# Start-up weight scaling: scale factor of Wq found through TensorE, and the low halves of the layer-1 weights respread over the second pipeline step

A Trainium2 kernel in raw Bass, reviewed for correctness before it was run.

## The reference

~~~python
import numpy as np
import jax
import jax.numpy as jnp
def _softmax(x, axis=-1):
    return jax.nn.softmax(x, axis=axis)
def _gelu(x):
    return jax.nn.gelu(x, approximate=True)
def _silu(x):
    return jax.nn.silu(x)
def _sigmoid(x):
    return jax.nn.sigmoid(x)
def _layernorm(x, axis=-1, eps=1e-5):
    m = jnp.mean(x, axis=axis, keepdims=True)
    v = jnp.var(x, axis=axis, keepdims=True)
    return (x - m) / jnp.sqrt(v + eps)
def _scatter_add(tgt, idx, src, axis=0):
    return tgt.at[idx].add(src)
def _segment_sum(src, seg, n):
    return jax.ops.segment_sum(src, seg, n)
kernel_name = 'mk_adj_preln_d2_adj_768_a32704'
def setup_inputs(seed: int = 0):
    np.random.seed(seed)
    _w = jnp.asarray
    def _rec_inputs():
        import jax
        import jax.numpy as jnp
        _gk = jax.random.key(seed)
        x = -0.0001538 + 1 * jax.random.normal(jax.random.fold_in(_gk, 1), (128, 64, 768), jnp.float32)
        _w = (1.0 + jnp.arange(64, dtype=jnp.float32)) ** -0.5
        _w = _w / _w.mean()
        _pij = jnp.clip(0.125 * _w[:, None] * _w[None, :], 0.0, 1.0)
        _a = jax.random.uniform(jax.random.fold_in(_gk, 2), (128, 64, 64)) < _pij
        _a = jnp.logical_or(_a, jnp.eye(64, dtype=bool))
        adj = _a
        return x, adj
    x, adj = _rec_inputs()
    def _L0_gnn_setup():
        import jax, jax.numpy as jnp
        import numpy as np
        B, S, H = (4, 2048, 768)
        NUM_HEADS = 6
        HEAD_SIZE = H // NUM_HEADS
        NEG = -9000000000000000.0
        def _heads(x):
            b, s, _ = x.shape
            return x.reshape(b, s, NUM_HEADS, HEAD_SIZE).transpose(0, 2, 1, 3)
        key = jax.random.key(seed)
        ks = jax.random.split(key, 10)
        seq_inputs = jax.random.normal(ks[0], (B, S, H), dtype=jnp.float32)
        gm = jax.random.randint(ks[1], (B, S, S), 0, 2) > 0
        graph_mask = gm | jnp.eye(S, dtype=bool)[None]
        sc = 1.0 / np.sqrt(H)
        Wq = jax.random.normal(ks[2], (H, H), dtype=jnp.float32) * sc
        bq = jnp.zeros((H,), dtype=jnp.float32)
        Wk = jax.random.normal(ks[3], (H, H), dtype=jnp.float32) * sc
        bk = jnp.zeros((H,), dtype=jnp.float32)
        Wv = jax.random.normal(ks[4], (H, H), dtype=jnp.float32) * sc
        bv = jnp.zeros((H,), dtype=jnp.float32)
        Wf = jax.random.normal(ks[5], (H, H), dtype=jnp.float32) * sc
        bf = jnp.zeros((H,), dtype=jnp.float32)
        return {'seq_inputs': seq_inputs, 'Wq': Wq, 'bq': bq, 'Wk': Wk, 'bk': bk, 'Wv': Wv, 'bv': bv, 'Wf': Wf, 'bf': bf, 'graph_mask': graph_mask}
    _L0_gnn_all = _L0_gnn_setup()
    _L0_gnn_in = {k: v for k, v in _L0_gnn_all.items() if k in ('Wq', 'bq', 'Wk', 'bk', 'Wv', 'bv', 'Wf', 'bf', )}
    del _L0_gnn_all
    def _L1_gnn_setup():
        import jax, jax.numpy as jnp
        import numpy as np
        ATT_HEAD = 12
        IN_DIM = 768
        OUT_DIM = IN_DIM // ATT_HEAD
        LEAKY_ALPHA = 0.2
        B, N = (8, 512)
        key = jax.random.key(seed)
        ks = jax.random.split(key, 8)
        feat_in = jax.random.normal(ks[0], (B, N, IN_DIM), dtype=jnp.float32)
        adj = jax.random.randint(ks[1], (B, N, N), 0, 2) > 0
        lim_W = float(np.sqrt(6.0 / (IN_DIM + OUT_DIM)))
        W = jax.random.uniform(ks[2], (ATT_HEAD, IN_DIM, OUT_DIM), minval=-lim_W, maxval=lim_W, dtype=jnp.float32)
        b = jnp.zeros((OUT_DIM,), dtype=jnp.float32)
        lim_w = float(np.sqrt(6.0 / (OUT_DIM + 1)))
        w_src = jax.random.uniform(ks[3], (ATT_HEAD, OUT_DIM, 1), minval=-lim_w, maxval=lim_w, dtype=jnp.float32)
        w_dst = jax.random.uniform(ks[4], (ATT_HEAD, OUT_DIM, 1), minval=-lim_w, maxval=lim_w, dtype=jnp.float32)
        std_H = float(np.sqrt(2.0 / (IN_DIM + IN_DIM)))
        H_w = jax.random.normal(ks[5], (IN_DIM, IN_DIM), dtype=jnp.float32) * std_H
        H_b = jax.random.normal(ks[6], (IN_DIM,), dtype=jnp.float32) * 0.01
        return {'feat_in': feat_in, 'adj': adj, 'W': W, 'b': b, 'w_src': w_src, 'w_dst': w_dst, 'H_w': H_w, 'H_b': H_b}
    _L1_gnn_all = _L1_gnn_setup()
    _L1_gnn_in = {k: v for k, v in _L1_gnn_all.items() if k in ('W', 'b', 'w_src', 'w_dst', 'H_w', 'H_b', )}
    del _L1_gnn_all
    return {
        "x": x,
        "adj": adj,
        "L0_gnn_Wq": _L0_gnn_in["Wq"],
        "L0_gnn_bq": _L0_gnn_in["bq"],
        "L0_gnn_Wk": _L0_gnn_in["Wk"],
        "L0_gnn_bk": _L0_gnn_in["bk"],
        "L0_gnn_Wv": _L0_gnn_in["Wv"],
        "L0_gnn_bv": _L0_gnn_in["bv"],
        "L0_gnn_Wf": _L0_gnn_in["Wf"],
        "L0_gnn_bf": _L0_gnn_in["bf"],
        "L1_gnn_W": _L1_gnn_in["W"],
        "L1_gnn_b": _L1_gnn_in["b"],
        "L1_gnn_w_src": _L1_gnn_in["w_src"],
        "L1_gnn_w_dst": _L1_gnn_in["w_dst"],
        "L1_gnn_H_w": _L1_gnn_in["H_w"],
        "L1_gnn_H_b": _L1_gnn_in["H_b"],
    }
def reference(x, adj, L0_gnn_Wq, L0_gnn_bq, L0_gnn_Wk, L0_gnn_bk, L0_gnn_Wv, L0_gnn_bv, L0_gnn_Wf, L0_gnn_bf, L1_gnn_W, L1_gnn_b, L1_gnn_w_src, L1_gnn_w_dst, L1_gnn_H_w, L1_gnn_H_b):
    import jax
    import jax.numpy as jnp
    def _L0_gnn_ref(seq_inputs, Wq, bq, Wk, bk, Wv, bv, Wf, bf, graph_mask):
        import jax, jax.numpy as jnp
        import numpy as np
        B, S, H = (4, 2048, 768)
        NUM_HEADS = 6
        HEAD_SIZE = H // NUM_HEADS
        NEG = -9000000000000000.0
        def _heads(x):
            b, s, _ = x.shape
            return x.reshape(b, s, NUM_HEADS, HEAD_SIZE).transpose(0, 2, 1, 3)
        q = _heads(seq_inputs @ Wq + bq)
        k = _heads(seq_inputs @ Wk + bk)
        v = _heads(seq_inputs @ Wv + bv)
        scores = jnp.einsum('bhqd,bhkd->bhqk', q, k) / np.sqrt(HEAD_SIZE)
        bias = jnp.where(graph_mask, 0.0, NEG)[:, None]
        probs = jax.nn.softmax(scores + bias, axis=-1)
        ctx = jnp.einsum('bhqk,bhkd->bhqd', probs, v)
        ctx = ctx.transpose(0, 2, 1, 3).reshape(seq_inputs.shape[0], seq_inputs.shape[1], H)
        return ctx @ Wf + bf
    def _L1_gnn_ref(feat_in, adj, W, b, w_src, w_dst, H_w, H_b):
        import jax, jax.numpy as jnp
        import numpy as np
        ATT_HEAD = 12
        IN_DIM = 768
        OUT_DIM = IN_DIM // ATT_HEAD
        LEAKY_ALPHA = 0.2
        B, N = (8, 512)
        h = jnp.einsum('bnd,ade->bane', feat_in, W)
        th = jnp.tanh(h)
        attn_src = jnp.einsum('bane,aeo->bano', th, w_src)
        attn_dst = jnp.einsum('bane,aeo->bano', th, w_dst)
        attn = attn_src + jnp.swapaxes(attn_dst, 2, 3)
        attn = jnp.where(attn >= 0, attn, LEAKY_ALPHA * attn)
        mask = ~adj[:, None, :, :]
        attn = jnp.where(mask, jnp.float32(-999.0), attn)
        attn = jax.nn.softmax(attn, axis=-1)
        feat_out = jnp.einsum('banm,bame->bane', attn, h) + b
        feat_out = jnp.swapaxes(feat_out, 1, 2).reshape(feat_in.shape[0], feat_in.shape[1], -1)
        feat_out = jax.nn.elu(feat_out)
        gate = jax.nn.sigmoid(feat_in @ H_w.T + H_b)
        return gate * feat_out + (1.0 - gate) * feat_in
    h = jnp.maximum(_layernorm(x, axis=-1), 0.0)
    x = x + _L0_gnn_ref(h, L0_gnn_Wq, L0_gnn_bq, L0_gnn_Wk, L0_gnn_bk, L0_gnn_Wv, L0_gnn_bv, L0_gnn_Wf, L0_gnn_bf, adj)
    h = jnp.maximum(_layernorm(x, axis=-1), 0.0)
    x = x + _L1_gnn_ref(h, adj, L1_gnn_W, L1_gnn_b, L1_gnn_w_src, L1_gnn_w_dst, L1_gnn_H_w, L1_gnn_H_b)
    return x
_drawn_inputs = setup_inputs
def setup_inputs(seed=0):
    import zlib
    import numpy as np
    out = dict(_drawn_inputs(seed))
    spreads = {'L0_gnn_bq': (0.0, 0.735),
     'L0_gnn_bk': (0.0, 2.0),
     'L0_gnn_bv': (0.0, 0.1),
     'L0_gnn_bf': (0.0, 0.1),
     'L1_gnn_b': (0.0, 0.1)}
    factors = {'L1_gnn_w_src': 10.908, 'L1_gnn_H_b': 38.737}
    for name, (base, spread) in spreads.items():
        noise = np.random.default_rng([zlib.crc32(name.encode()), seed]).standard_normal(out[name].shape)
        drawn = base * np.exp(spread * noise) if base else spread * noise
        out[name] = jnp.asarray(drawn.astype(out[name].dtype))
    for name, factor in factors.items():
        out[name] = (out[name] * factor).astype(out[name].dtype)
    return out
~~~

## The kernel before

This version passed the check below.

Parts that the change does not touch are left out, as marked.

~~~python
from contextlib import ExitStack
import concourse.bass as bass
import numpy as np
from concourse import mybir
F32 = mybir.dt.float32
F16 = mybir.dt.float16
BF16 = mybir.dt.bfloat16
U32 = mybir.dt.uint32
U8 = mybir.dt.uint8
ALU = mybir.AluOpType
ACT = mybir.ActivationFunctionType
AX_X = mybir.AxisListType.X
AX_XY = mybir.AxisListType.XY
MAX_OVER_PARTITIONS = bass.bass_isa.ReduceOp.max
P = 128
T = 2
EPS = 1e-5
NEG_L0 = 9.0e15
NEG_L1 = -999.0
ALPHA = 0.2
DMA = 16
HN = 1024.0
W_TOP = 2.0 ** 13
HV = 2.0 ** -19
VS = 2.0 ** -20
B_TOP = 2.0 ** 13
P_TOP = 2.0 ** 14
EXPONENT = 0x7F800000
TINY = 2.0 ** -100
WQ, WK, WV, WF, WL, WG = range(6)
BY_LARGEST = (WL,)
# ... lines 32 to 46 left out
def build_two_layer_gnn(nc, x, adj, wq, bq, wk, bk, wv, bv, wf, bf, wl, b1, w_src, w_dst, wg, bg, out):
    G, N, C = x.shape
    KT = C // P
# ... lines 50 to 52 left out
    GROUPS = G * N // (P * T)
    INV_SQRT_D = 1.0 / float(np.sqrt(128.0))
# ... lines 55 to 58 left out
    with ExitStack() as ctx:
        def sb(name, shape, dt=F32):
            return ctx.enter_context(nc.sbuf_tensor(name, shape, dt))
        def sem(name):
            return ctx.enter_context(nc.semaphore(name))
        pair_att = [ctx.enter_context(nc.psum_tensor(f"pair_att{t}", [P, 1024], F32)) for t in range(2)]
        pair_prj = [ctx.enter_context(nc.psum_tensor(f"pair_prj{t}", [P, 1024], F32)) for t in range(2)]
# ... lines 66 to 81 left out
        of_graph = sb("of_graph", [P, 2])
        logit_lhs = sb("logit_lhs", [P, T, P], BF16)
        dst_terms = sb("dst_terms", [P, T, 3 * PARTS1], BF16)
        parts = sb("parts", [P, T, 2, PARTS1], BF16)
        rest = sb("rest", [P, T, 2, H1])
        neg_l1 = sb("neg_l1", [P, 1])
        zero = sb("zero", [P, 1])
        to_true = sb("to_true", [P, 1])
        minus_half = sb("minus_half", [P, T])
        w_top = sb("w_top", [P, 6, 2])
        w_all = sb("w_all", [P, 6, 2])
        w_pow = sb("w_pow", [P, 8])
        w_rec = sb("w_rec", [P, 8])
        w_scale = sb("w_scale", [P, 8])
        w_undo = sb("w_undo", [P, 8])
        bv_scale = sb("bv_scale", [P, 2])
        adj_u8 = sb("adj_u8", [P, T, N], U8)
        not_adj = sb("not_adj", [P, T, N], U8)
        bias0 = sb("bias0", [P, T, N])
        bn_out = [sb(f"bn_out{n}", [P, T, 2, 6]) for n in range(2)]
        mean_var = [sb(f"mean_var{n}", [P, T, 2]) for n in range(2)]
        var_eps = [sb(f"var_eps{n}", [P, T]) for n in range(2)]
        rstd = [sb(f"rstd{n}", [P, T]) for n in range(2)]
        shift = [sb(f"shift{n}", [P, T]) for n in range(2)]
        keep_rstd = sb("keep_rstd", [P, T])
# ... lines 107 to 145 left out
        GAPS = H1 + 1
        SPREAD = (GAPS + H1) * N
# ... lines 148 to 170 left out
        LANDED = 2 * T * DMA
# ... lines 172 to 177 left out
        const_made = sem("const_made")
        eye_cleared = sem("eye_cleared")
        eye_made = sem("eye_made")
        rows_marked = sem("rows_marked")
        weight_top = [sem(f"weight_top{m}") for m in range(6)]
        weight_all = sem("weight_all")
        scale_step = sem("scale_step")
        weight_scaled = sem("weight_scaled")
        weight_hi = sem("weight_hi")
        weight_ready = sem("weight_ready")
        wq_hi = sem("wq_hi")
        wq_ready = sem("wq_ready")
        reduce_tried = sem("reduce_tried")
        bv_loaded = sem("bv_loaded")
        bf_loaded = sem("bf_loaded")
        rows_loaded = sem("rows_loaded")
        x1_loaded = sem("x1_loaded")
        adj_loaded = sem("adj_loaded")
        out_stored = sem("out_stored")
        bias0_made = sem("bias0_made")
        not_adj_made = sem("not_adj_made")
        bn_done = [sem(f"bn_done{n}") for n in range(2)]
        mean_done = [sem(f"mean_done{n}") for n in range(2)]
        var_ready = [sem(f"var_ready{n}") for n in range(2)]
        rstd_ready = [sem(f"rstd_ready{n}") for n in range(2)]
# ... lines 203 to 291 left out
        GRAPHS = 2 * DMA
        def made_ready(m, half):
            return 2 * (m - WK) + half + 1
        def chunk(c):
# ... lines 296 to 306 left out
        def _(sp):
# ... lines 308 to 332 left out
            for dst, src in ((src_row, w_src), (dst_row, w_dst)):
                sp.dma_start(dst[:], src.rearrange("a e o -> (a e o)").partition_broadcast(P)).then_inc(const_loaded, DMA)
            sp.wait_ge(weight_ready, made_ready(WK, 1))
            load_weight(WG)
            def transpose_rows(n, part, ht, g):
# ... lines 338 to 345 left out
            def one(i, now, mid, last, nxt):
# ... lines 347 to 352 left out
                if mid:
                    if isinstance(j, int) and j == 0:
                        sp.wait_ge(weight_ready, made_ready(WG, 1))
                    else:
                        after_held(sp, transposes_held, g_psum, 2 * j)
# ... lines 358 to 398 left out
        def _(pe):
            def weight(m, k, part):
                return (w_hi, w_lo)[part][:, m, k, :]
            def project_rows(m, lhs, t, pair, done):
# ... lines 403 to 407 left out
                mm.then_inc(done, 1)
            def project_columns(m, half, pair, done, whole=True):
                for c in range(3):
                    o = (3 * half + c) * P
# ... lines 412 to 431 left out
            def bias_of_values():
                pe.wait_ge(bv_split, 2)
                pe.wait_ge(v_ready, 2)
                pe.wait_ge(weight_ready, made_ready(WF, 1))
                for lo, hi in ((0, 512), (512, C)):
                    for k in range(KT):
                        for n, (a, b) in enumerate(((0, 0), (0, 1), (1, 0))):
                            mm = nc.tensor.matmul(pair_prj[1][:, lo:hi], (bv_hi, bv_lo)[a][:, k, :],
                                                  weight(WF, k, b)[:, lo:hi],
                                                  start=(k == 0 and n == 0), stop=(k == KT - 1 and n == 2))
                mm.then_inc(bv_psum, 1)
            pe.wait_ge(eye_made, 2)
            for t in range(T):
                pe.wait_ge(rows_first, t + 1)
                transpose_rows(t, t_first)
            def one(i, now, mid, last, nxt):
                j, p = i - 1, i - 2
                first = isinstance(i, int) and i == 0
                first_mid = isinstance(i, int) and i == 1
                tail, final = mid and not now, last and not mid
                def project_h(t):
                    pe.wait_ge(ht_landed[1], LANDED * (j + 1))
                    if now:
                        pe.wait_ge(v_ready, 2 * i + t + 1)
                    project_rows(WL, lambda a, k: (ht1_hi, ht1_lo)[a][:, k, t * P:(t + 1) * P], t,
                                 pair_prj[t], h_psum)
                def project_v(t):
                    if first:
                        pe.wait_ge(weight_ready, made_ready(WV, 1))
                    pe.wait_ge(k_ready, 2 * i + t + 1)
                    project_rows(WV, lambda a, k: (ht0_hi, ht0_lo)[a][:, k, t * P:(t + 1) * P], t,
# ... lines 463 to 492 left out
                def project_gate(t):
                    if first_mid:
                        pe.wait_ge(weight_ready, made_ready(WG, 1))
                    pe.wait_ge(h_ready, 2 * j + t + 1)
                    project_rows(WG, lambda a, k: (ht1_hi, ht1_lo)[a][:, k, t * P:(t + 1) * P], t,
# ... lines 498 to 546 left out
                if now:
                    if first:
                        pe.wait_ge(weight_ready, made_ready(WK, 0))
                    pe.wait_ge(q_ready, 2 * i + 1)
                    project_columns(WK, 0, pair_prj[0], k_psum)
                if last:
                    attend(1)
                if now:
                    if first:
                        pe.wait_ge(weight_ready, made_ready(WK, 1))
                    pe.wait_ge(q_ready, 2 * i + 2)
                    project_columns(WK, 1, pair_prj[1], k_psum)
# ... lines 559 to 566 left out
                if mid:
                    if first_mid:
                        pe.wait_ge(weight_ready, made_ready(WL, 1))
                    project_h(0)
                    project_h(1)
# ... lines 572 to 586 left out
        def _(dve):
            made = [0]
            def scale(ins):
                made[0] += 1
                ins.then_inc(scale_step, 1)
                dve.wait_ge(scale_step, made[0])
            def col(tensor, n):
                return tensor[:, n:n + 1]
            def power_of_two(dst, src):
                scale(nc.vector.tensor_scalar(dst.bitcast(U32), src.bitcast(U32), EXPONENT, None, ALU.bitwise_and))
                scale(nc.vector.tensor_scalar(dst, dst, TINY, None, ALU.max))
            def largest(m, half):
                dve.wait_ge(weight_loaded[m][half], DMA)
                nc.vector.tensor_reduce(w_top[:, m, half:half + 1], staging[m][:, :, columns(half)], AX_XY, ALU.max,
                                        apply_absolute_value=True).then_inc(weight_top[m], 1)
            def scale_weight(m):
                dve.wait_ge(weight_all, m + 1)
                scale(nc.vector.tensor_tensor(col(w_pow, m), w_all[:, m, 0:1], w_all[:, m, 1:2],
                                              ALU.max if m in BY_LARGEST else ALU.add))
                power_of_two(col(w_pow, m), col(w_pow, m))
                scale(nc.vector.reciprocal(col(w_rec, m), col(w_pow, m)))
                nc.vector.tensor_scalar(col(w_scale, m), col(w_rec, m), W_TOP, None, ALU.mult).then_inc(weight_scaled, 1)
                undo = 1.0 / W_TOP if m == WF else 1.0 / (W_TOP * HN)
                scale(nc.vector.tensor_scalar(col(w_undo, m), col(w_pow, m), undo, None, ALU.mult))
                if m == WL:
                    scale(nc.vector.tensor_scalar(col(w_undo, 7), col(w_undo, WL), 1.0 / (HV * P_TOP), None, ALU.mult))
            def split_bias_of_values():
                dve.wait_ge(bv_loaded, 2 * DMA)
                scale(nc.vector.tensor_reduce(col(w_pow, 6), bv_row, AX_X, ALU.max, apply_absolute_value=True))
                power_of_two(col(w_pow, 6), col(w_pow, 6))
                scale(nc.vector.reciprocal(col(w_rec, 6), col(w_pow, 6)))
                scale(nc.vector.tensor_scalar(col(bv_scale, 0), col(w_rec, 6), B_TOP, None, ALU.mult))
                scale(nc.vector.tensor_scalar(col(bv_scale, 1), col(w_pow, 6), 1.0 / B_TOP, None, ALU.mult))
# ... lines 620 to 622 left out
                across = bv_col[:].unsqueeze(2).broadcast_to([P, KT, P])
                nc.vector.tensor_scalar(bv_hi, across, col(bv_scale, 0), None, ALU.mult).then_inc(bv_split, 1)
                dve.wait_ge(bv_split, 1)
                nc.vector.scalar_tensor_tensor(bv_lo, across, col(bv_scale, 0), bv_hi, ALU.mult,
                                               ALU.subtract).then_inc(bv_split, 1)
            def low_weight(m, half):
                dve.wait_ge(weight_hi, made_ready(m, half))
                nc.vector.scalar_tensor_tensor(w_lo[:, m, :, columns(half)], staging[m][:, :, columns(half)],
                                               col(w_scale, m), w_hi[:, m, :, columns(half)],
                                               ALU.mult, ALU.subtract).then_inc(weight_ready, 1)
            def low_of_wq(c):
                dve.wait_ge(wq_hi, c + 1)
                nc.vector.scalar_tensor_tensor(w_lo[:, WQ, :, chunk(c)], staging[WQ][:, :, chunk(c)], col(w_scale, WQ),
                                               w_hi[:, WQ, :, chunk(c)], ALU.mult, ALU.subtract).then_inc(wq_ready, 1)
            def moments(n, src, t):
                for c in range(2):
# ... lines 639 to 664 left out
            def biased_columns(half, pair, dst, bias, m, ready):
                nc.vector.scalar_tensor_tensor(
                    dst[:, 3 * half:3 * half + 3, :], pair[:, 0:C].rearrange("p (c n) -> p c n", c=3), col(w_undo, m),
                    bias[:, 3 * half:3 * half + 3].unsqueeze(2).broadcast_to([P, 3, 2 * P]),
                    ALU.mult, ALU.add).then_inc(ready, 1)
            def p1_low(t, g):
                dve.wait_ge(p1_hi_made, 2 * g + t + 1)
# ... lines 672 to 677 left out
            def sum_and_invert(t, g):
                n = 2 * g + t + 1
                dve.wait_ge(exp1_ready, n)
                nc.vector.tensor_reduce(sum1[:, t, :], p1[:, t], AX_X, ALU.add).then_inc(sum1_ready, 1)
                dve.wait_ge(sum1_ready, n)
                nc.vector.reciprocal(rinv1[:, t, :], sum1[:, t, :]).then_inc(rinv1_ready, 1)
# ... lines 684 to 699 left out
            def output_last(t, p):
                s1, s2, s3 = scratch(t, p)
                n = 2 * p + t + 1
                dve.wait_ge(o_exp, n)
                nc.vector.scalar_tensor_tensor(s1, s2, -1.0, s1, ALU.add, ALU.max).then_inc(elu_ready, 1)
                dve.wait_ge(elu_ready, n)
                dve.wait_ge(h_again, n)
                nc.vector.tensor_tensor(s2, s1, s3, ALU.subtract).then_inc(diff_ready, 1)
                dve.wait_ge(diff_ready, n)
                dve.wait_ge(gate_ready, n)
                nc.vector.scalar_tensor_tensor(s2, gate[:, t, :], 1.0, s2, ALU.add, ALU.mult).then_inc(gated, 1)
                dve.wait_ge(gated, n)
                nc.vector.scalar_tensor_tensor(keep[:, t, :], s2, 0.5, keep[:, t, :], ALU.mult, ALU.add)\
                    .then_inc(summed, 1)
            dve.wait_ge(eye_made, 1)
            nc.vector.tensor_copy(ident_bf[:], ident[:]).then_inc(rows_marked, 1)
            nc.vector.tensor_reduce(of_head[:], ident[:, 0:3 * PARTS1].rearrange("p (q a) -> p a q", a=H1), AX_X,
                                    ALU.add).then_inc(rows_marked, 1)
            nc.vector.tensor_reduce(of_graph[:], ident[:, PARTS1:3 * PARTS1].rearrange("p (g q) -> p g q", g=2), AX_X,
                                    ALU.add).then_inc(rows_marked, 1)
            for t in range(T):
                nc.vector.tensor_scalar(dst_terms[:, t, :], ident[:, 0:3 * PARTS1], 0.0, 0.5, ALU.mult, ALU.add)\
                    .then_inc(rows_marked, 1)
            dve.wait_ge(rows_marked, 3 + T)
            nc.vector.tensor_copy(logit_lhs[:].rearrange("p t (g n) -> p t g n", g=2),
                                  of_graph[:].unsqueeze(1).unsqueeze(3).broadcast_to([P, T, 2, N]))\
                .then_inc(rows_marked, 1)
            dve.wait_ge(rows_loaded, DMA)
            variance(0, rows, 0)
            offset(0, 0)
            largest(WQ, 1)
            for t in range(T):
                low_part_transposed(t, 0, ht0_hi, ht0_lo, ht_first_hi, ht_first)
            scale_weight(WQ)
            for c in range(3):
                low_of_wq(c)
            largest(WK, 1)
            low_of_wq(3)
            scale_weight(WK)
            low_of_wq(4)
            low_of_wq(5)
            dve.wait_ge(columns_loaded, 2 * DMA)
            def one(i, now, mid, last, nxt):
                j, p = i - 1, i - 2
                first = isinstance(i, int) and i == 0
                tail, final = mid and not now, last and not mid
                def h_low(t):
# ... lines 747 to 749 left out
                def source_and_target(t):
                    dve.wait_ge(src_prod, 2 * j + t + 1)
                    nc.vector.tensor_reduce(src_dst[:, t, 0, :], heads1(tanh_scratch(t, j)[1]), AX_X, ALU.add).then_inc(src_ready, 1)
                    dve.wait_ge(dst_prod, 2 * j + t + 1)
                    nc.vector.tensor_reduce(src_dst[:, t, 1, :], heads1(tanh_scratch(t, j)[2]), AX_X, ALU.add).then_inc(dst_ready, 1)
                def low_values(t):
                    dve.wait_ge(v_hi_ready, 2 * i + t + 1)
                    nc.vector.scalar_tensor_tensor(vals_lo[:, t, :], pair_prj[t][:, 0:C], VS, vals_hi[:, t, :],
                                                   ALU.mult, ALU.subtract).then_inc(v_ready, 1)
                def scaled_scores():
                    dve.wait_ge(adj_loaded, DMA * (i + 1))
                    nc.vector.tensor_scalar(bias0[:], adj_u8[:], -1.0, NEG_L0, ALU.add, ALU.mult).then_inc(bias0_made, 1)
                    dve.wait_ge(bias0_made, i + 1)
                    for t in range(T):
# ... lines 764 to 770 left out
                def shift0():
                    dve.wait_ge(s_ready, 2 * i + 2)
                    nc.vector.tensor_reduce(max0[:], p0, AX_X, ALU.max).then_inc(max0_ready, 1)
                    dve.wait_ge(max0_ready, i + 1)
                    nc.vector.tensor_tensor(p0, p0, max0[:].unsqueeze(2).broadcast_to(wide), ALU.subtract)\
                        .then_inc(shifted0, 1)
                def normal0():
                    dve.wait_ge(exp0_ready, i + 1)
                    nc.vector.tensor_reduce(sum0[:], p0, AX_X, ALU.add).then_inc(sum0_ready, 1)
                    dve.wait_ge(sum0_ready, i + 1)
                    nc.vector.reciprocal(rinv0[:], sum0[:]).then_inc(rinv0_ready, 1)
# ... lines 782 to 805 left out
                def keep_x1(t):
                    dve.wait_ge(bf_added, 2 * i + t + 1)
                    dve.wait_ge(f_psum, 2 * i + t + 1)
                    nc.vector.scalar_tensor_tensor(x1[:, t, :], pair_prj[t][:, 0:C], col(w_undo, WF), x1[:, t, :],
                                                   ALU.mult, ALU.add).then_inc(x1_ready, 1)
                def gate_argument(t):
                    dve.wait_ge(g_psum, 2 * j + t + 1)
                    nc.vector.scalar_tensor_tensor(gate[:, t, :], pair_prj[t][:, 0:C], col(w_undo, WG), bg_row[:],
                                                   ALU.mult, ALU.add).then_inc(g_ready, 1)
                def split_source_and_target():
                    whole = src_dst[:].rearrange("p t s a -> p (t s) a")
# ... lines 817 to 836 left out
                def mask_and_shift(t):
# ... lines 838 to 844 left out
                    dve.wait_ge(masked1, n)
                    nc.vector.tensor_reduce(max1[:, t, :], p1[:, t], AX_X, ALU.max).then_inc(max1_ready, 1)
                    dve.wait_ge(max1_ready, n)
                    nc.vector.tensor_tensor(p1[:, t], p1[:, t], max1[:, t, :].unsqueeze(2).broadcast_to([P, H1, N]),
                                            ALU.subtract).then_inc(shifted1, 1)
                def fold_bias():
                    dve.wait_ge(bf_loaded, DMA)
                    dve.wait_ge(bv_psum, 1)
                    nc.vector.scalar_tensor_tensor(bf_row[:], pair_prj[1][:, 0:C], col(w_undo, 6), bf_row[:],
                                                   ALU.mult, ALU.add).then_inc(bf_folded, 1)
                if first:
                    dve.wait_ge(q_psum, 1)
# ... lines 857 to 883 left out
                    offset(0, 1)
                    fold_bias()
                    low_part(0, 0, 1)
                    low_part(0, 1, 2)
                    largest(WL, 0)
                    largest(WL, 1)
                    keep_x1(0)
                    scale_weight(WL)
                    keep_x1(1)
                    nc.vector.tensor_scalar(not_adj[:], adj_u8[:], -1.0, 1.0, ALU.mult, ALU.add)\
                        .then_inc(not_adj_made, 1)
                    scale_weight(WG)
                    for half in range(2):
                        low_weight(WL, half)
                    return
                if mid:
                    dve.wait_ge(x1_ready, 2 * j + 2)
                    variance(1, x1, j)
                    offset(1, j)
                if last:
                    p1_low(1, p)
                if now:
                    dve.wait_ge(q_psum, 2 * i + 1)
                    biased_columns(0, pair_prj[0], qt, bq_col, WQ, q_ready)
                if isinstance(i, int) and i == 1:
                    for half in range(2):
                        low_weight(WG, half)
                if last:
                    sum_and_invert(1, p)
                if mid:
                    low_part(1, 0, 2 * j + 1)
                    low_part(1, 1, 2 * j + 2)
                if now:
                    dve.wait_ge(q_psum, 2 * i + 2)
                    biased_columns(1, pair_prj[1], qt, bq_col, WQ, q_ready)
                if last:
                    output_first(0, p)
                    output_min(0, p)
                if now:
                    dve.wait_ge(k_psum, 2 * i + 1)
                    if last:
                        dve.wait_ge(pt1_hi_landed[1], GRAPHS * (p + 1))
                        dve.wait_ge(pt1_lo_landed[1], GRAPHS * (p + 1))
                    biased_columns(0, pair_prj[0], kt, bk_col, WK, k_ready)
                if last:
                    output_last(0, p)
                    output_first(1, p)
                if now:
                    dve.wait_ge(k_psum, 2 * i + 2)
                    biased_columns(1, pair_prj[1], kt, bk_col, WK, k_ready)
                if last:
                    output_min(1, p)
                if nxt:
                    dve.wait_ge(rows_loaded, DMA * (i + 2))
                    variance(0, rows, i + 1)
                if last:
                    output_last(1, p)
                if nxt:
                    offset(0, i + 1)
                if now:
                    low_values(0)
                    scaled_scores()
                    shift0()
# ... lines 947 to 986 left out
        def _(act):
            def magnitudes(m, half):
                act.wait_ge(weight_loaded[m][half], DMA)
                nc.scalar.activation(w_hi[:, m, :, columns(half)], staging[m][:, :, columns(half)], ACT.Abs,
                                     accum_out=w_top[:, m, half:half + 1]).then_inc(weight_top[m], 1)
            def high_weight(m, half):
                act.wait_ge(weight_scaled, m + 1)
                nc.scalar.activation(w_hi[:, m, :, columns(half)], staging[m][:, :, columns(half)], ACT.Copy,
                                     scale=w_scale[:, m:m + 1]).then_inc(weight_hi, 1)
            def relu_of_normal(dst, n, src, t):
                return nc.scalar.activation(dst[:, t, :], src[:, t, :], ACT.Relu, bias=shift[n][:, t:t + 1],
# ... lines 998 to 1003 left out
            def p1_high(t, g):
                act.wait_ge(exp1_ready, 2 * g + t + 1)
                if t == 1:
                    act.wait_ge(p1_lo_made, 2 * g + 1)
                    act.wait_ge(pt1_hi_landed[0], GRAPHS * (g + 1))
                nc.scalar.activation(blocks(e1[0]), p1[:, t], ACT.Copy, scale=P_TOP).then_inc(p1_hi_made, 1)
            def exponentials1(t, g):
                act.wait_ge(shifted1, 2 * g + t + 1)
                nc.scalar.activation(p1[:, t], p1[:, t], ACT.Exp).then_inc(exp1_ready, 1)
            def h_from_kept(t, p):
                after(act, y_ready, 2 * p if is_late(t, p) else 2 * p + t)
                act.wait_ge(kept, p + 1)
                nc.scalar.activation(scratch(t, p)[2], keep[:, t, :], ACT.Relu, bias=keep_shift[:, t:t + 1],
                                     scale=keep_rstd[:, t:t + 1]).then_inc(h_again, 1)
            def output_exp(t, p):
                act.wait_ge(o_min, 2 * p + t + 1)
                nc.scalar.activation(scratch(t, p)[1], scratch(t, p)[1], ACT.Exp).then_inc(o_exp, 1)
            def output_parts(t, p):
                h_from_kept(t, p)
                output_exp(t, p)
            act.wait_ge(const_made, 6)
            nc.scalar.activation(keep_shift[:], minus_half[:], ACT.Abs)
            act.wait_ge(shift_ready[0], 1)
            for t in range(T):
                relu_of_normal(rows, 0, rows, t).then_inc(rows_first, 1)
            magnitudes(WQ, 0)
            for t in range(T):
                act.wait_ge(t_first, t + 1)
                nc.scalar.activation(ht0_hi[:, :, t * P:(t + 1) * P],
                                     pair_prj[t][:, 0:C].rearrange("p (k n) -> p k n", k=KT), ACT.Copy)\
                    .then_inc(ht_first_hi, 1)
            act.wait_ge(weight_scaled, WQ + 1)
            for c in range(KT):
                nc.scalar.activation(w_hi[:, WQ, :, chunk(c)], staging[WQ][:, :, chunk(c)], ACT.Copy,
                                     scale=w_scale[:, WQ:WQ + 1]).then_inc(wq_hi, 1)
                if c == 2:
                    magnitudes(WK, 0)
            high_weight(WK, 0)
            magnitudes(WV, 0)
# ... lines 1043 to 1048 left out
            def one(i, now, mid, last, nxt):
# ... lines 1050 to 1068 left out
                def context_high(t):
                    act.wait_ge(ct_psum, 2 * i + t + 1)
                    nc.scalar.activation(ct_hi[:, t].rearrange("p k n -> p (k n)"), pair_att[t][:, 0:C], ACT.Copy,
                                         scale=1.0 / P_TOP).then_inc(ct_hi_ready, 1)
                def gate_tanh(t):
                    act.wait_ge(g_ready, 2 * j + t + 1)
                    nc.scalar.activation(gate[:, t, :], gate[:, t, :], ACT.Tanh, scale=0.5).then_inc(gate_ready, 1)
                def logit_left():
                    act.wait_ge(lhs_psum, j + 1)
                    nc.scalar.activation(logit_lhs[0:PARTS1].rearrange("p t n -> p (t n)"),
                                         pair_prj[0][0:PARTS1, 0:T * P], ACT.Copy).then_inc(logit_lhs_ready, 1)
                def logits_out(t):
                    act.wait_ge(z_psum, 2 * j + t + 1)
                    nc.scalar.activation(p1[:, t], pair_att[t][:, 0:C].rearrange("p (a n) -> p a n", a=H1), ACT.Copy)\
                        .then_inc(z_ready, 1)
                if last:
                    p1_high(1, p)
                if mid:
                    if isinstance(i, int) and i == 1:
                        act.wait_ge(weight_ready, made_ready(WG, 1))
                    act.wait_ge(shift_ready[1], j + 1)
                    act.wait_ge(ht_landed[0], LANDED * (i if now else GROUPS - 1))
                    normalise(1, x1)
                if last:
                    output_parts(0, p)
                    output_parts(1, p)
                if now and not first:
                    high_values(0)
                if nxt and not first:
                    act.wait_ge(shift_ready[0], i + 2)
                    act.wait_ge(ht_landed[1], LANDED * (j + 1))
                    normalise(0, rows)
                if now:
                    act.wait_ge(s_psum, 2 * i + 2)
                    nc.scalar.activation(gaps(19 * C), zero[:].unsqueeze(2).unsqueeze(3).broadcast_to([P, 2, GAPS, N]),
                                         ACT.Copy).then_inc(p0_gaps, 1)
                    act.wait_ge(shifted0, i + 1)
                    nc.scalar.activation(p0, p0, ACT.Exp).then_inc(exp0_ready, 1)
                    if first:
                        high_values(0)
                    else:
                        high_values(1)
                    act.wait_ge(p0_ready, i + 1)
                    nc.scalar.activation(blocks(e0[0]), p0, ACT.Copy, scale=P_TOP).then_inc(p0_hi_made, 1)
                    if first:
                        high_values(1)
                if mid:
                    h_parts(0)
                    h_parts(1)
                    gate_tanh(0)
                if now:
                    context_high(0)
                    context_high(1)
                if first:
                    act.wait_ge(shift_ready[0], 2)
                    normalise(0, rows)
                    act.wait_ge(weight_ready, made_ready(WF, 1))
                    for half in range(2):
                        magnitudes(WG, half)
# ... lines 1128 to 1142 left out
        def _(pool):
            nc.gpsimd.memset(ident[:], 0.0).then_inc(eye_cleared, 1)
            pool.wait_ge(eye_cleared, 1)
            nc.gpsimd.affine_select(out=ident[:], in_=ident[:], compare_op=ALU.not_equal, fill=1.0, base=0,
                                    pattern=[[-1, P]], channel_multiplier=1).then_inc(eye_made, 1)
            nc.gpsimd.memset(in_graph[:], 0.0).then_inc(eye_cleared, 1)
            nc.gpsimd.memset(neg_l1[:], NEG_L1).then_inc(const_made, 1)
            nc.gpsimd.memset(minus_half[:], -0.5).then_inc(const_made, 1)
            nc.gpsimd.memset(zero[:], 0.0).then_inc(const_made, 1)
            nc.gpsimd.memset(to_true[:], 1.0 / HN).then_inc(const_made, 1)
            pool.wait_ge(eye_cleared, 2)
            for g in range(2):
                pool.wait_ge(const_made, 4 + g)
                nc.gpsimd.memset(in_graph[N * g:N * g + N, g:g + 1], 1.0).then_inc(const_made, 1)
            pool.wait_ge(const_made, 6)
            pool.wait_ge(eye_made, 1)
            nc.gpsimd.tensor_tensor(node_eye[:], ident[:, 0:N], ident[:, N:P], ALU.add).then_inc(eye_made, 1)
            pool.wait_ge(const_made, 6)
            def top_weight(m):
                pool.wait_ge(weight_top[m], 2)
                nc.gpsimd.partition_all_reduce(w_all[:, m], w_top[:, m], P, MAX_OVER_PARTITIONS)\
                    .then_inc(weight_all, 1)
            def power(n, g):
                pool.wait_ge(var_ready[n], g + 1)
                nc.gpsimd.tensor_tensor(rstd[n][:], var_eps[n][:], minus_half[:], ALU.pow).then_inc(rstd_ready[n], 1)
            nc.gpsimd.partition_all_reduce(w_all[:, WQ], minus_half[:], P, MAX_OVER_PARTITIONS).then_inc(reduce_tried, 1)
            power(0, 0)
            pool.wait_ge(reduce_tried, 1)
            for m in (WQ, WK, WV, WF):
                top_weight(m)
            pool.wait_ge(eye_made, 2)
            power(0, 1)
            pool.wait_ge(const_loaded, 4 * DMA)
            def one(i, now, mid, last, nxt):
                j, p = i - 1, i - 2
                first = isinstance(i, int) and i == 0
                tail, final = mid and not now, last and not mid
                def add_bias(t):
                    pool.wait_ge(o_norm, 2 * p + t + 1)
                    o = scratch(t, p)[0].rearrange("p (a n) -> p a n", a=H1)
                    nc.gpsimd.tensor_tensor(o, o, b1_row[:].unsqueeze(1).broadcast_to([P, H1, E1]), ALU.add)\
                        .then_inc(o_biased, 1)
                def add_h(t):
                    pool.wait_ge(summed, 2 * p + t + 1)
                    nc.gpsimd.tensor_tensor(keep[:, t, :], keep[:, t, :], scratch(t, p)[2], ALU.add)\
                        .then_inc(y_ready, 1)
                def keep_copy():
# ... lines 1190 to 1193 left out
                    nc.gpsimd.tensor_tensor(keep_shift[:], shift[1][:], both, ALU.mult)
                    nc.gpsimd.tensor_copy(keep, x1).then_inc(kept, 1)
                def products(t):
                    th, by_src, by_dst = tanh_scratch(t, j)
                    pool.wait_ge(th_ready, 2 * j + t + 1)
                    if tail:
                        pool.wait_ge(y_ready, 2 * p + 1)
                    elif t == 0:
                        after(pool, summed, 2 * p + 2)
                    else:
                        pool.wait_ge(dst_ready, 2 * j + 1)
                    nc.gpsimd.tensor_tensor(by_src, th, src_row[:], ALU.mult).then_inc(src_prod, 1)
                    nc.gpsimd.tensor_tensor(by_dst, th, dst_row[:], ALU.mult).then_inc(dst_prod, 1)
                def target_terms():
                    pool.wait_ge(parts_ready, j + 1)
                    shape = [P, T, 2, PARTS1]
                    nc.gpsimd.tensor_tensor(
# ... lines 1211 to 1233 left out
                if mid:
                    if now:
                        after_held(pool, gaps_held, ct_psum, 2 * i + 2)
                    nc.gpsimd.memset(gaps(past_qt), 0.0).then_inc(p1_gaps, 1)
                if now:
                    pool.wait_ge(x1_loaded, DMA * (i + 1))
                    if first:
                        pool.wait_ge(bf_folded, 1)
                    for t in range(T):
                        nc.gpsimd.tensor_tensor(x1[:, t, :], x1[:, t, :], bf_row[:], ALU.add).then_inc(bf_added, 1)
                if first:
                    top_weight(WL)
                    top_weight(WG)
            steps(pool, one)
_INS = ['x', 'adj', 'L0_gnn_Wq', 'L0_gnn_bq', 'L0_gnn_Wk', 'L0_gnn_bk', 'L0_gnn_Wv', 'L0_gnn_bv', 'L0_gnn_Wf',
        'L0_gnn_bf', 'L1_gnn_W', 'L1_gnn_b', 'L1_gnn_w_src', 'L1_gnn_w_dst', 'L1_gnn_H_w', 'L1_gnn_H_b']
def kernel(**inputs):
# ... lines 1251 to 1259 left out
    args = [nc.dram_tensor(f"in_{n}", arrays[n].shape, mybir.dt.from_np(arrays[n].dtype), kind="ExternalInput").ap()
            for n in _INS]
    out = nc.dram_tensor("out_0", arrays['x'].shape, F32, kind="ExternalOutput").ap()
# ... lines 1263 to 1266 left out
~~~

## The change

The change shortens the path to the first Q projection. The largest magnitude of Wq is now taken on VectorE for both halves, turned by a small matmul against the identity, reduced, and spread to all partitions by a matmul with ones, in place of the Pool cross-partition reduce and its warm-up call. The low parts of the two layer-1 weights leave the end of step 0 and the early part of step 1. They are slotted between the Q and K evacuations of step 1, and ScalarE's wait for them moves down to just before `h_parts`.

~~~diff
--- before.py
+++ after.py
@@ -90,8 +90,10 @@
         minus_half = sb("minus_half", [P, T])
         w_top = sb("w_top", [P, 6, 2])
         w_all = sb("w_all", [P, 6, 2])
         w_pow = sb("w_pow", [P, 8])
+        wq_rows = sb("wq_rows", [P, 1])
+        ones = sb("ones", [P, P])
         w_rec = sb("w_rec", [P, 8])
         w_scale = sb("w_scale", [P, 8])
         w_undo = sb("w_undo", [P, 8])
         bv_scale = sb("bv_scale", [P, 2])
@@ -186,9 +188,12 @@
         weight_hi = sem("weight_hi")
         weight_ready = sem("weight_ready")
         wq_hi = sem("wq_hi")
         wq_ready = sem("wq_ready")
-        reduce_tried = sem("reduce_tried")
+        wq_turned = sem("wq_turned")
+        wq_halves = sem("wq_halves")
+        wq_spread = sem("wq_spread")
+        ones_made = sem("ones_made")
         bv_loaded = sem("bv_loaded")
         bf_loaded = sem("bf_loaded")
         rows_loaded = sem("rows_loaded")
         x1_loaded = sem("x1_loaded")
@@ -443,8 +448,15 @@
             pe.wait_ge(eye_made, 2)
             for t in range(T):
                 pe.wait_ge(rows_first, t + 1)
                 transpose_rows(t, t_first)
+            pe.wait_ge(weight_top[WQ], 2)
+            nc.tensor.matmul(pair_att[0][0:2, 0:P], w_top[:, WQ, :], ident[:], start=True, stop=True)\
+                .then_inc(wq_turned, 1)
+            pe.wait_ge(wq_halves, 1)
+            pe.wait_ge(ones_made, 1)
+            nc.tensor.matmul(pair_att[0][:, 512:513], ones[0:2, :], wq_rows[0:2, :], start=True, stop=True)\
+                .then_inc(wq_spread, 1)
             def one(i, now, mid, last, nxt):
                 j, p = i - 1, i - 2
                 first = isinstance(i, int) and i == 0
                 first_mid = isinstance(i, int) and i == 1
@@ -599,11 +611,17 @@
                 dve.wait_ge(weight_loaded[m][half], DMA)
                 nc.vector.tensor_reduce(w_top[:, m, half:half + 1], staging[m][:, :, columns(half)], AX_XY, ALU.max,
                                         apply_absolute_value=True).then_inc(weight_top[m], 1)
             def scale_weight(m):
-                dve.wait_ge(weight_all, m + 1)
-                scale(nc.vector.tensor_tensor(col(w_pow, m), w_all[:, m, 0:1], w_all[:, m, 1:2],
-                                              ALU.max if m in BY_LARGEST else ALU.add))
+                if m == WQ:
+                    dve.wait_ge(wq_turned, 1)
+                    nc.vector.tensor_reduce(wq_rows[0:2, :], pair_att[0][0:2, 0:P], AX_X, ALU.max).then_inc(wq_halves, 1)
+                    dve.wait_ge(wq_spread, 1)
+                    scale(nc.vector.tensor_copy(col(w_pow, m), pair_att[0][:, 512:513]))
+                else:
+                    dve.wait_ge(weight_all, m)
+                    scale(nc.vector.tensor_tensor(col(w_pow, m), w_all[:, m, 0:1], w_all[:, m, 1:2],
+                                                  ALU.max if m in BY_LARGEST else ALU.add))
                 power_of_two(col(w_pow, m), col(w_pow, m))
                 scale(nc.vector.reciprocal(col(w_rec, m), col(w_pow, m)))
                 nc.vector.tensor_scalar(col(w_scale, m), col(w_rec, m), W_TOP, None, ALU.mult).then_inc(weight_scaled, 1)
                 undo = 1.0 / W_TOP if m == WF else 1.0 / (W_TOP * HN)
@@ -726,12 +744,13 @@
                 .then_inc(rows_marked, 1)
             dve.wait_ge(rows_loaded, DMA)
             variance(0, rows, 0)
             offset(0, 0)
+            largest(WQ, 0)
             largest(WQ, 1)
+            scale_weight(WQ)
             for t in range(T):
                 low_part_transposed(t, 0, ht0_hi, ht0_lo, ht_first_hi, ht_first)
-            scale_weight(WQ)
             for c in range(3):
                 low_of_wq(c)
             largest(WK, 1)
             low_of_wq(3)
@@ -892,10 +911,8 @@
                     keep_x1(1)
                     nc.vector.tensor_scalar(not_adj[:], adj_u8[:], -1.0, 1.0, ALU.mult, ALU.add)\
                         .then_inc(not_adj_made, 1)
                     scale_weight(WG)
-                    for half in range(2):
-                        low_weight(WL, half)
                     return
                 if mid:
                     dve.wait_ge(x1_ready, 2 * j + 2)
                     variance(1, x1, j)
@@ -905,18 +922,19 @@
                 if now:
                     dve.wait_ge(q_psum, 2 * i + 1)
                     biased_columns(0, pair_prj[0], qt, bq_col, WQ, q_ready)
                 if isinstance(i, int) and i == 1:
-                    for half in range(2):
-                        low_weight(WG, half)
+                    low_weight(WL, 0)
                 if last:
                     sum_and_invert(1, p)
                 if mid:
                     low_part(1, 0, 2 * j + 1)
                     low_part(1, 1, 2 * j + 2)
                 if now:
                     dve.wait_ge(q_psum, 2 * i + 2)
                     biased_columns(1, pair_prj[1], qt, bq_col, WQ, q_ready)
+                if isinstance(i, int) and i == 1:
+                    low_weight(WL, 1)
                 if last:
                     output_first(0, p)
                     output_min(0, p)
                 if now:
@@ -924,14 +942,18 @@
                     if last:
                         dve.wait_ge(pt1_hi_landed[1], GRAPHS * (p + 1))
                         dve.wait_ge(pt1_lo_landed[1], GRAPHS * (p + 1))
                     biased_columns(0, pair_prj[0], kt, bk_col, WK, k_ready)
+                if isinstance(i, int) and i == 1:
+                    low_weight(WG, 0)
                 if last:
                     output_last(0, p)
                     output_first(1, p)
                 if now:
                     dve.wait_ge(k_psum, 2 * i + 2)
                     biased_columns(1, pair_prj[1], kt, bk_col, WK, k_ready)
+                if isinstance(i, int) and i == 1:
+                    low_weight(WG, 1)
                 if last:
                     output_min(1, p)
                 if nxt:
                     dve.wait_ge(rows_loaded, DMA * (i + 2))
@@ -1025,9 +1047,8 @@
             nc.scalar.activation(keep_shift[:], minus_half[:], ACT.Abs)
             act.wait_ge(shift_ready[0], 1)
             for t in range(T):
                 relu_of_normal(rows, 0, rows, t).then_inc(rows_first, 1)
-            magnitudes(WQ, 0)
             for t in range(T):
                 act.wait_ge(t_first, t + 1)
                 nc.scalar.activation(ht0_hi[:, :, t * P:(t + 1) * P],
                                      pair_prj[t][:, 0:C].rearrange("p (k n) -> p k n", k=KT), ACT.Copy)\
@@ -1083,10 +1104,8 @@
                         .then_inc(z_ready, 1)
                 if last:
                     p1_high(1, p)
                 if mid:
-                    if isinstance(i, int) and i == 1:
-                        act.wait_ge(weight_ready, made_ready(WG, 1))
                     act.wait_ge(shift_ready[1], j + 1)
                     act.wait_ge(ht_landed[0], LANDED * (i if now else GROUPS - 1))
                     normalise(1, x1)
                 if last:
@@ -1111,8 +1130,10 @@
                     act.wait_ge(p0_ready, i + 1)
                     nc.scalar.activation(blocks(e0[0]), p0, ACT.Copy, scale=P_TOP).then_inc(p0_hi_made, 1)
                     if first:
                         high_values(1)
+                if isinstance(i, int) and i == 1:
+                    act.wait_ge(weight_ready, made_ready(WG, 1))
                 if mid:
                     h_parts(0)
                     h_parts(1)
                     gate_tanh(0)
@@ -1164,12 +1185,11 @@
                     .then_inc(weight_all, 1)
             def power(n, g):
                 pool.wait_ge(var_ready[n], g + 1)
                 nc.gpsimd.tensor_tensor(rstd[n][:], var_eps[n][:], minus_half[:], ALU.pow).then_inc(rstd_ready[n], 1)
-            nc.gpsimd.partition_all_reduce(w_all[:, WQ], minus_half[:], P, MAX_OVER_PARTITIONS).then_inc(reduce_tried, 1)
+            nc.gpsimd.memset(ones[:], 1.0).then_inc(ones_made, 1)
             power(0, 0)
-            pool.wait_ge(reduce_tried, 1)
-            for m in (WQ, WK, WV, WF):
+            for m in (WK, WV, WF):
                 top_weight(m)
             pool.wait_ge(eye_made, 2)
             power(0, 1)
             pool.wait_ge(const_loaded, 4 * DMA)
~~~

## The check

The check is the build for the chip, then a run in the instruction-level simulator with its race detector on. The run must end, and the outputs must be finite and agree with the reference within bounds. The ways it can end:

A. it passes
B. a data race: two accesses to the same memory (SBUF, PSUM or DRAM) that nothing orders, a PSUM bank conflict among them
C. a semaphore race: a wait that different increments can meet, or an increment or clear that is not ordered with a wait and can change what the wait sees
D. deadlock or hang: instructions wait on each other for ever, whether the build finds the cycle, the simulator stops, or the run times out
E. NaN or inf turns up in an output or on the way
F. wrong values: finite, but they differ from the reference by more than the check allows
G. a read of memory that was never written or still holds another tile's data, or an access out of bounds
H. the build refuses the kernel: no space, an operand or instruction that the hardware rules do not allow, or a check of the builder such as low-precision accumulation
I. the chip stops the program with an error

## The review, before the run

**The new Wq chain.** `largest(WQ, 0)` and `largest(WQ, 1)` both run on DVE and raise `weight_top[WQ]` to 2, which is what PE awaits. The first matmul has K=128, M=2, N=128 and gives `[2,128]` in `pair_att[0]` columns 0:128. DVE reduces that to `wq_rows[0:2]` and raises `wq_halves`. PE then multiplies `ones[0:2,:]` (K=2, M=128) by `wq_rows` (N=1) into column 512.
- Column 512 is the first word of the pair's second 2 KiB bank, and the first bank's read has ended through `wq_halves`, so no bank is shared at that moment.
- Both matmuls carry `start=True, stop=True`, and only words they wrote are read. The fp32 operands are legal.
- `ones` is covered by `ones_made` and `ident` by `eye_made` at 2.

**Reuse of `pair_att[0]`.** DVE's copy out goes through `scale(...)`, which waits for its own completion. PE's attention work on that buffer needs Q and K, built from low weights that DVE makes afterwards. It is ordered.

**Start-up cycle check.** DVE now waits for PE before `low_part_transposed`. PE needs `rows_first` from ACT, and ACT needs `shift_ready[0]`, which follows `offset(0, 0)`, earlier in DVE order. ACT's copies to `ht0_hi` do not need DVE. There is no cycle.

**Counts.** Pool now raises `weight_all` for WK, WV, WF, WL, WG, giving 1 to 5. The waits are `m` = 1 to 5. `weight_scaled` still counts from WQ, so `m + 1` stays right. `w_all[:, WQ]` is no longer written, and no visible line reads it.

**Numerics.** The divisor is now the sum of two half maxima, cut to a power of two. That sum is at least the largest weight, so scaled weights stay below 2 × 2^13 = 16384, inside fp16. `w_undo` uses the same `w_pow`.

**Low weights in step 1.** The order stays WL0, WL1, WG0, WG1, so `made_ready` (7, 8, 9, 10) matches. `weight_hi` for these must come from ACT before step 1: the old ACT wait for WG stood at the head of step 1 and could not have passed otherwise.
- With the new DVE order, leaving that wait before `normalise(1, x1)` would close a cycle: `low_part(1, 0, ...)` needs the normalised rows and precedes `low_weight(WG, 1)`. Moving it is necessary.
- SP still waits for WG before the step-1 transposes. Of PE's semaphores, DVE reaches WG1 needing only `q_psum` and `k_psum`, which do not need those transposes.
- PE's `project_h` comes after WL1 and after V. No cycle appears.

**Staging reuse, the least trusted place.** Staging may share bytes with later buffers, and those definitions are left out. ACT now runs `normalise(1, x1)` before WG is ready.
- Its wait on `ht_landed[0]`, and the mirror wait on `ht_landed[1]` before `normalise(0, rows)`, indicate that both write the same row buffer.
- Step 0 already writes that buffer while WL and WG staging are live, ahead of `magnitudes(WG, half)`. So it should not overlap them.
- `qt`, `kt`, the values and `p0` were likewise written in step 0.
- `h_parts` and the SP transposes remain guarded. `products` follows `th_ready`.
- The one new step-1 write without a visible guard is Pool's `tensor_copy(keep, x1)`. If `keep` lay over WL staging, the old order may have come from DVE program order before `shift_ready[1]`, and that order is now gone. Nothing shown says that it does.

**Space.** `ones` adds 512 bytes per partition and `wq_rows` adds a little. The semaphore count rises by three, against the 256 on the core, of which some are reserved. Neither looks decisive, though the total SBUF use is not shown.

Chances: A 74, B 11, C 1, D 4, E 1, F 3, G 2, H 3, I 1.

Forecast: A

## The result

The version passed the check. It also gave the right result on a Trainium2 chip.

## An earlier try

An earlier version of this change deadlocked:

~~~text
DeadlockException: Deadlock detected!
simulate(): machine quiescent with 58 timeline(s) still parked — deadlock:
  core 0 I-1000: parked on DeviceAcquire { device: Engine { engine: PE, component: WAIT_STAGE }, role: OTHER, parts: DeviceParts { mask: 65535, mode: 0 } }
  core 0 I-1001: parked on DeviceAcquire { device: Engine { engine: PE, component: WAIT_STAGE }, role: OTHER, parts: DeviceParts { mask: 65535, mode: 0 } }
  core 0 I-1002: parked on DeviceAcquire { device: Engine { engine: PE, component: WAIT_STAGE }, role: OTHER, parts: DeviceParts { mask: 65535, mode: 0 } }
  core 0 I-1003: parked on DeviceAcquire { device: Engine { engine: PE, component: WAIT_STAGE }, role: OTHER, parts: DeviceParts { mask: 65535, mode: 0 } }
  core 0 I-1004: parked on DeviceAcquire { device: Engine { engine: PE, component: WAIT_STAGE }, role: OTHER, parts: DeviceParts { mask: 65535, mode: 0 } }
  core 0 I-1005: parked on DeviceAcquire { device: Engine { engine: PE, component: WAIT_STAGE }, role: OTHER, parts: DeviceParts { mask: 65535, mode: 0 } }
  core 0 I-1006: parked on DeviceAcquire { device: Engine { engine: PE, component: WAIT_STAGE }, role: OTHER, parts: DeviceParts { mask: 65535, mode: 0 } }
[cut]
~~~

From that version to this one:

~~~diff
--- before.py
+++ after.py
@@ -1099,20 +1099,18 @@
                     nc.scalar.activation(logit_lhs[0:PARTS1].rearrange("p t n -> p (t n)"),
                                          pair_prj[0][0:PARTS1, 0:T * P], ACT.Copy).then_inc(logit_lhs_ready, 1)
                 def logits_out(t):
                     act.wait_ge(z_psum, 2 * j + t + 1)
                     nc.scalar.activation(p1[:, t], pair_att[t][:, 0:C].rearrange("p (a n) -> p a n", a=H1), ACT.Copy)\
                         .then_inc(z_ready, 1)
                 if last:
                     p1_high(1, p)
                 if mid:
-                    if isinstance(i, int) and i == 1:
-                        act.wait_ge(weight_ready, made_ready(WG, 1))
                     act.wait_ge(shift_ready[1], j + 1)
                     act.wait_ge(ht_landed[0], LANDED * (i if now else GROUPS - 1))
                     normalise(1, x1)
                 if last:
                     output_parts(0, p)
                     output_parts(1, p)
                 if now and not first:
                     high_values(0)
                 if nxt and not first:
@@ -1127,18 +1125,20 @@
                     nc.scalar.activation(p0, p0, ACT.Exp).then_inc(exp0_ready, 1)
                     if first:
                         high_values(0)
                     else:
                         high_values(1)
                     act.wait_ge(p0_ready, i + 1)
                     nc.scalar.activation(blocks(e0[0]), p0, ACT.Copy, scale=P_TOP).then_inc(p0_hi_made, 1)
                     if first:
                         high_values(1)
+                if isinstance(i, int) and i == 1:
+                    act.wait_ge(weight_ready, made_ready(WG, 1))
                 if mid:
                     h_parts(0)
                     h_parts(1)
                     gate_tanh(0)
                 if now:
                     context_high(0)
                     context_high(1)
                 if first:
                     act.wait_ge(shift_ready[0], 2)
~~~

## Which parts matter

Each of these was run through the same check:

- the change without its part at lines 447 to 605 (from `def one(i, now, mid, last, nxt):`) of the kernel before: deadlocked ("DeadlockException: Deadlock detected! / simulate(): machine quiescent with 29 timeline(s) still parked — deadlock: /   core 0 I-3184: parked on SemWait { wait: SyncWait { sync_type: semaphore, id: 124, ant_name: Some("weight_all"), wait_mode: sem_ge_imm, wait_value: Some(1), wait_reg: None }, receive_overhead_ns: 7 }")

## Why

**Wq's scale on DVE and PE.** `weight_top[WQ]` reaches 2 through `largest(WQ, 0)` and `largest(WQ, 1)`, and PE awaits that before turning `w_top[:, WQ, :]`. From there every hand-over has its own semaphore. `wq_turned` precedes DVE's reduce, `wq_halves` and `ones_made` precede the second matmul, and `wq_spread` precedes the copy into `w_pow`.
- The second matmul reads only `ones[0:2, :]` and `wq_rows[0:2, :]`. Rows 2 to 127 of `wq_rows` are never written, so a full-height operand would have been a read of memory that was never written (not run).
- The scratch is `pair_att[0]`. `pair_prj[0]` still holds the transposed rows that ACT copies to `ht0_hi`. Nothing orders that copy before the new matmuls, so using `pair_prj[0]` would have raced (not run).

**Start-up order.** On DVE, `offset(0, 0)` stands before the wait on `wq_turned`. On Pool, `power(0, 0)` stands before `top_weight(WK)`. ACT's `rows_first` increments stand before its wait on `weight_scaled`. So PE can finish the transposes and both new matmuls.

**The `weight_all` count.** Pool now calls `top_weight` for WK, WV, WF, WL and WG, which makes 5 increments, and the new waits are `m` = 1 to 5. The run without the PE matmuls and the new `scale_weight` body shows what the old wait does.
- It deadlocked with a wait on `weight_all` for 1, which is the old `m + 1` for WQ.
- In code order, DVE's `scale_weight(WQ)` precedes its `largest(WK, 1)`, and ACT's wait on `weight_scaled` precedes `magnitudes(WK, 0)`.
- Pool's first remaining call, `top_weight(WK)`, needs both of those. DVE therefore waits for Pool, and Pool for increments that lie beyond DVE's and ACT's waits.
- With the new body but `m + 1` kept in the other branch, each remaining wait would ask for one increment too many (not run). WK's wait for 2 would need `top_weight(WV)`, hence `magnitudes(WV, 0)`, which on ACT stands after `high_weight(WK, 0)` and its wait for WK's own scale. WG's wait would ask for a sixth increment that never comes.

**Numerics.** The ones matmul adds the two half maxima and gives every partition the same sum. `power_of_two` keeps only the exponent, so the sum is below twice the kept power, and scaled weights stay below 2 × 2^13 = 16384. `w_undo` comes from the same `w_pow`, so the power cancels.

**Low weights in step 1.** The order on `weight_ready` is still WL0, WL1, WG0, WG1, that is 7, 8, 9, 10. The earlier try kept ACT's wait for 10 ahead of `normalise(1, x1)`, and it deadlocked. The only difference from the passing version is where that wait stands.
- On ACT, the wait preceded `normalise(1, x1)`.
- On DVE, `low_part(1, 0, ...)` and `low_part(1, 1, ...)` precede `low_weight(WG, 1)`.
- The body of `low_part` is left out. If it needs the normalised rows, ACT waits for DVE's `low_weight(WG, 1)` while DVE waits for ACT's `normalise`.

At the new place ACT has already passed `act.wait_ge(shifted0, i + 1)`. DVE's `shift0()` in step 1 stands after `low_weight(WG, 1)`, so the wait asks only for work that DVE has already reached.

**SP and PE in step 1.** SP waits for 10 before its layer-1 transposes, and PE's `project_h` needs those. Of PE's semaphores, the printed DVE code of step 1 waits on `q_psum` and `k_psum` before `low_weight(WG, 1)`. PE's K projections stand before `project_h`, so they do not wait for the transposes.

**What the evidence leaves open.** The deadlock print is cut and shows only PE timelines, so the exact DVE wait is not seen. Where the staging buffers lie in memory is left out. That `normalise(1, x1)` or the copy into `keep` does no harm to staging rests on the passing run with the race detector, not on a printed line.

## On a chip

Two consecutive VectorE instructions need not see each other's result on the chip: the VectorE page of the Trainium skill ("VectorE: DVE Perf Modes") measures stale reads on the chip where no semaphore stands between them. In the new chain the code has a wait at each such step, through `wq_halves` with `wq_spread` and through `scale_step`. The chip run gave the right result.

## The review in hindsight

The forecast of A was right. The deciding step was the low-weight trace: "leaving that wait before `normalise(1, x1)` would close a cycle". The earlier try had exactly that placement and deadlocked. The count of `weight_all` as 1 to 5 was also right, and the run without the PE matmuls and the new `scale_weight` body shows the old wait to be fatal beside the shortened Pool list.

There is one real gap. The review closed the moved wait with "Moving it is necessary" and then checked SP and PE, but it did not check ACT at the new position. ACT now passes the waits on `s_psum`, `shifted0` and `p0_ready` first. The line that settles it is `act.wait_ge(shifted0, i + 1)`, because DVE's `shift0()` follows `low_weight(WG, 1)`.

The doubt about `tensor_copy(keep, x1)` overwriting staging was fair, since the layout is left out. It was the stated place of least trust, and the race detector reported nothing there.

## What to carry to other kernels

When work moves later in one engine's program, list every wait on its semaphore in the other engines. Ask whether each such wait now stands ahead of something that the moved work's engine needs first; here one wait left in its old place deadlocked the kernel. When a producer drops out of a counted semaphore, recount the increments and check the value in every wait on it, because keeping the old wait together with the shortened producer list also deadlocked.
